# A change to a kernel

A Trainium2 kernel in Tile. Each change is traced through the code before it is run; then its result is given, and at the end why.

## The inputs

From the reference program:

~~~python
kernel_name = 'mk_conv_preact_d2_conv_nchw512_8a238e'
~~~

The reference program's inputs, by name, type and shape:

~~~text
x: float32 [8, 512, 32, 32]
L0_conv_cv1_w: float32 [512, 512, 1, 1]
L0_conv_cv1_bn: float32 [4, 512]
L0_conv_cv2_w: float32 [512, 1024, 1, 1]
L0_conv_cv2_bn: float32 [4, 512]
L0_conv_m_cv1_w: float32 [2, 256, 256, 3, 3]
L0_conv_m_cv1_bn: float32 [2, 4, 256]
L0_conv_m_qkv_w: float32 [2, 768, 256, 1, 1]
L0_conv_m_rw: float32 [2, 1, 4, 64, 1, 32]
L0_conv_m_rh: float32 [2, 1, 4, 64, 32, 1]
L0_conv_m_cv2_w: float32 [2, 256, 256, 1, 1]
L0_conv_m_cv2_bn: float32 [2, 4, 256]
L1_conv_conv: float32 [512, 512, 1, 1]
L1_conv_S: float32 [512, 16]
L1_conv_T: float32 [512, 16]
~~~

## The kernel

This version passes the check below. Parts that the changes do not touch are left out, as marked.

~~~python
from contextlib import ExitStack
import concourse.bass as bass
import concourse.tile as tile
from concourse import mybir
from concourse.bass import ts
from concourse.masks import make_identity
from concourse._compat import with_exitstack
F32 = mybir.dt.float32
AF = mybir.ActivationFunctionType
ALU = mybir.AluOpType
AX = mybir.AxisListType
PSUM = bass.MemoryType.PSUM
P = 128
NB = 8
CT = 4
IT = 2
F = 32
HW = F * F
HALF = 512
NBLK = 2
HD = 64
NG = 16
KT = 8
NGR = 17
BN_CV1, BN_CV2, BN_M1, BN_M2, BN_ALL = 0, 4, 8, 12, 16
@with_exitstack
def conv_preact_kernel(ctx: ExitStack, tc: tile.TileContext, x, cv1, cv2, mcv1, qkv, mcv2, bn, rw, rh, conv, s_in, t_in, out):
    nc = tc.nc
    stt = nc.vector.scalar_tensor_tensor
    def pool(name, bufs, **kw):
        return ctx.enter_context(tc.tile_pool(name=name, bufs=bufs, **kw))
# ... lines 32 to 42 stand in the diff
    wt = pool("wt", 3)
    ps_l = pool("ps_l", 1, space=PSUM)
    ps_m = pool("ps_m", 1, space=PSUM)
    ps_o = pool("ps_o", 1, space=PSUM)
    ps_f = pool("ps_f", 3, space=PSUM)
    def pair(p, tag, name):
        return p.tile([P, 2, HALF], F32, tag=tag, name=name)
    def bank(name):
        return ps_f.tile([P, HALF], F32, tag="bank", name=name)
    def half_tile(name):
        return tp.tile([P, HALF], F32, tag="t", name=name)
    def flat(t):
        return t.rearrange("p a b -> p (a b)")
    def load(dst, src):
        nc.sync.dma_start(out=dst, in_=src)
    def weights(name, shape, src):
        t = wp.tile([P, *shape], F32, tag="w", name=name)
        load(t, src)
        return t
    bn_sb = const.tile([P, 4, BN_ALL], F32, name="bn_sb")
    s_sb = const.tile([P, 2, CT, NG], F32, name="s_sb")
    rw_sb = const.tile([P, NBLK, IT, F], F32, name="rw_sb")
    rh_sb = const.tile([P, NBLK, IT, F], F32, name="rh_sb")
    w_m1 = [[dram.tile([P, IT, IT, 3, P], F32, name=f"w_m1_{i}_{r}") for r in range(6)] for i in range(NBLK)]
    w_l1 = [dram.tile([P, CT, 256], F32, name=f"w_l1_{c}") for c in range(2)]
    r_dram = [dram.tile([P, IT, HW], F32, name=f"r_{i}") for i in range(NBLK)]
    y_dram = [[dram.tile([P, IT, HW], F32, name=f"y_{n}_{j}") for j in range(4)] for n in range(NB)]
    x2_dram = [dram.tile([P, 2, CT, HALF], F32, name=f"x2_{n}") for n in range(NB)]
# ... lines 71 to 79 left out
    nc.gpsimd.affine_select(out=g3, in_=g3, pattern=[[-16, 8], [0, 16]], compare_op=ALU.is_ge, fill=0.0, base=0, channel_multiplier=1)
    nc.gpsimd.affine_select(out=g3, in_=g3, pattern=[[16, 8], [0, 16]], compare_op=ALU.is_ge, fill=0.0, base=15, channel_multiplier=-1)
    ybuf = const.tile([P, IT, F + 4, F], F32, name="ybuf")
    nc.vector.memset(ybuf, 0.0)
    planes = [const.tile([P, NGR, F + 2], F32, name=f"plane{j}") for j in range(4)]
# ... lines 85 to 87 left out
    def y_rows(c, h):
        return ybuf[:, c, 1 + 16 * h : 17 + 16 * h].rearrange("p r x -> p (r x)")
    bn_s = const.tile([P, BN_ALL], F32, name="bn_s")
    bn_b = const.tile([P, BN_ALL], F32, name="bn_b")
    def bn_silu(dst, src, col):
        nc.scalar.activation(dst, src, AF.Silu, bias=bn_b[:, col : col + 1], scale=bn_s[:, col : col + 1])
    class GroupNorm:
        def __init__(self, name):
            self.name = name
            self.st = small.tile([P, CT, 2, 6], F32, tag="st", bufs=3, name=f"st_{name}")
        def stats(self, k, h, src):
            nc.vector.bn_stats(self.st[:, k, h], src)
        def mean(self):
            self.mv = small.tile([P, CT, 2], F32, tag="mv", name=f"mv_{self.name}")
            for k in range(CT):
                nc.vector.bn_aggr(self.mv[:, k], self.st[:, k].rearrange("p h s -> p (h s)"))
            ps = bank(f"gm_{self.name}")
            nc.tensor.matmul(ps[:, :CT], gmat, self.mv[:, :, 0], start=True, stop=True)
            self.gm = small.tile([P, CT], F32, tag="gm", name=f"gms_{self.name}")
            nc.vector.tensor_copy(self.gm, ps[:, :CT])
            self.d = small.tile([P, CT], F32, tag="gd", name=f"gd_{self.name}")
            nc.vector.tensor_tensor(self.d, self.mv[:, :, 0], self.gm, ALU.subtract)
            nc.vector.tensor_tensor(self.d, self.d, self.d, ALU.mult)
            nc.vector.tensor_tensor(self.d, self.d, self.mv[:, :, 1], ALU.add)
        def var(self):
            ps = bank(f"gv_{self.name}")
            nc.tensor.matmul(ps[:, :CT], gmat, self.d, start=True, stop=True)
            v = small.tile([P, CT], F32, tag="gv", name=f"gvs_{self.name}")
            nc.vector.tensor_scalar_add(v, ps[:, :CT], 1e-5)
            self.rstd = small.tile([P, CT], F32, tag="gr", name=f"gr_{self.name}")
            nc.gpsimd.tensor_tensor(self.rstd, v, mhalf[:, :CT], ALU.pow)
            self.off = small.tile([P, CT], F32, tag="go", name=f"go_{self.name}")
            stt(self.off, self.gm, -1.0, self.rstd, ALU.mult, ALU.mult)
        def apply(self, k, dst, src):
            nc.vector.tensor_scalar(dst, src, self.rstd[:, k : k + 1], self.off[:, k : k + 1], ALU.mult, ALU.add)
    def accumulate(ps, terms):
        for n, (w, moving) in enumerate(terms):
            nc.tensor.matmul(ps, w, moving, start=(n == 0), stop=(n == len(terms) - 1))
            if n % 2 and n < len(terms) - 1:
                yield 1.72
        yield 1.72 if len(terms) % 2 == 0 else 0.86
# ... lines 129 to 161 stand in the diff
            groups = ybuf.rearrange("p c r x -> p (c r x)").rearrange("p (g r x) -> p g r x", r=4, x=F)
            d = [groups[:, 0:NGR, r] for r in range(4)] + [groups[:, 1 : NGR + 1, r] for r in range(2)]
            def temp(nm):
                return wt.tile([P, NGR, F], F32, tag="wt", name=f"{nm}_{name}")
            def plane():
                plane_count[0] += 1
                return planes[plane_count[0] % 4]
            def inner(u):
                return u[:, :, 1 : F + 1]
            def product(r, u):
                w = weights(f"w_m1_{name}_{r}", (IT, IT, 3, P), w_m1[i][r])
                ps = bank(f"m1_{name}_{r}")
                terms = [(c, dx) for c in range(IT) for dx in range(3)]
                for co in range(IT):
                    for j, (c, dx) in enumerate(terms):
                        nc.tensor.matmul(
                            ps[:, ts(co, 256)].rearrange("p (t x) -> p t x", x=F),
                            w[:, co, c, dx],
                            u[:, 9 * c : 9 * c + 8, dx : dx + F],
                            start=(j == 0),
                            stop=(j == len(terms) - 1),
                        )
                        if j % 3 == 2 and (co, j) != (1, 5):
# ... lines 185 to 196 stand in the diff
            u1, u2 = plane(), plane()
            nc.vector.tensor_tensor(inner(u1), a, b, ALU.add)
            nc.vector.tensor_tensor(inner(u2), a, b, ALU.subtract)
            a, b = temp("a2"), temp("b2")
            nc.vector.tensor_tensor(a, d[4], d[2], ALU.subtract)
            nc.vector.tensor_tensor(b, d[3], d[1], ALU.subtract)
            u3, u4 = plane(), plane()
            stt(inner(u3), b, 2.0, a, ALU.mult, ALU.add)
            stt(inner(u4), b, -2.0, a, ALU.mult, ALU.add)
            yield from product(1, u1)
            nc.scalar.copy(mm[:, 0], self.ps)
            yield from product(2, u2)
            u0, u5 = plane(), plane()
            nc.gpsimd.tensor_tensor(inner(u0), d[0], d[2], ALU.subtract)
            nc.gpsimd.tensor_tensor(inner(u5), d[5], d[3], ALU.subtract)
            stt(inner(u0), inner(u0), 4.0, a, ALU.mult, ALU.add)
            stt(inner(u5), b, -4.0, inner(u5), ALU.mult, ALU.add)
            nc.vector.tensor_tensor(ss[:, 0], mm[:, 0], self.ps, ALU.add)
            nc.vector.tensor_tensor(dd[:, 0], mm[:, 0], self.ps, ALU.subtract)
            yield from product(3, u3)
            nc.scalar.copy(mm[:, 1], self.ps)
            yield from product(4, u4)
            nc.vector.tensor_tensor(ss[:, 1], mm[:, 1], self.ps, ALU.add)
            nc.vector.tensor_tensor(dd[:, 1], mm[:, 1], self.ps, ALU.subtract)
            stt(y[1], tx(dd[:, 1]), 2.0, tx(dd[:, 0]), ALU.mult, ALU.add)
            stt(y[2], tx(ss[:, 1]), 4.0, tx(ss[:, 0]), ALU.mult, ALU.add)
            nc.vector.tensor_tensor(ss[:, 0], ss[:, 0], ss[:, 1], ALU.add)
            stt(dd[:, 0], dd[:, 1], 8.0, dd[:, 0], ALU.mult, ALU.add)
            yield from product(0, u0)
            nc.vector.tensor_tensor(y[0], tx(self.ps), tx(ss[:, 0]), ALU.add)
            yield from product(5, u5)
            nc.vector.tensor_tensor(y[3], tx(self.ps), tx(dd[:, 0]), ALU.add)
            for co in range(IT):
                bn_silu(z[:, co], z[:, co], BN_M1 + IT * i + co)
# ... lines 231 to 242 stand in the diff
                        yield from accumulate(
                            ps, [(w[:, c, ts(IT * sel + hp, P)], z[:, c, ts(h, HALF)]) for c in range(IT)]
                        )
# ... lines 246 to 267 stand in the diff
            w = weights(f"w_m2_{name}", (IT, 256), mcv2[i])
            q = self.q
            for h in range(2):
                res = pair(gr, "gr", f"res_{name}_{h}")
                load(res, y_dram[n][1 + i][:, :, ts(h, HALF)])
                for co in range(IT):
                    ps = bank(f"m2_{name}_{co}_{h}")
                    yield from accumulate(ps, [(w[:, c, ts(co, P)], q[:, c, ts(h, HALF)]) for c in range(IT)])
                    t = half_tile(f"m2s_{name}_{co}_{h}")
                    bn_silu(t, ps, BN_M2 + IT * i + co)
# ... lines 278 to 292 stand in the diff
                for c in range(2):
                    co = 2 * cp + c
                    w = weights(f"w_cv2_{n}_{h}_{co}", (2 * CT, P), cv2[co])
                    ps = bank(f"cv2_{n}_{h}_{co}")
                    yield from accumulate(ps, [(w[:, k], ys[k // 2][:, k % 2]) for k in range(2 * CT)])
                    t = half_tile(f"cv2s_{n}_{h}_{co}")
                    bn_silu(t, ps, BN_CV2 + co)
# ... lines 300 to 333 stand in the diff
            lg = pair(ps_l, "lg", f"lg_{self.name}_{t}")
# ... lines 335 to 341 stand in the diff
            self.st.append(st)
            if t == 1:
                self.mx = pair(one, "mx", f"mx_{self.name}")
                nc.vector.tensor_tensor(flat(self.mx), flat(self.st[0]), flat(lg), ALU.max)
            elif t > 1:
                nc.vector.tensor_tensor(flat(self.mx), flat(self.mx), flat(lg), ALU.max)
        def top(self):
            self.nm = small.tile([P, 2, 4], F32, tag="nm", name=f"nm_{self.name}")
            for h in range(2):
                mt = bank(f"mt_{self.name}_{h}").rearrange("p (c i) -> p c i", i=P)
                for c in range(4):
                    nc.tensor.transpose(mt[:, c], self.mx[:, h, ts(c, P)], ident)
                nc.vector.tensor_reduce(self.nm[:, h], mt, AX.X, ALU.max, negate=True)
        def spread(self):
            self.mb = pair(ps_m, "mb", f"mb_{self.name}")
            for h in range(2):
                for c in range(4):
                    nc.tensor.transpose(self.mb[:, h, ts(c, P)], self.nm[:, h, c : c + 1].to_broadcast([P, P]), ident)
        def soften(self, t):
            st = flat(self.st[t])
            nc.vector.tensor_tensor(st, st, flat(self.mb), ALU.add)
            nc.scalar.activation(st, st, AF.Exp)
            if t == 1:
                self.acc = pair(one, "acc", f"sum_{self.name}")
                nc.gpsimd.tensor_tensor(flat(self.acc), flat(self.st[0]), st, ALU.add)
            elif t > 1:
                nc.gpsimd.tensor_tensor(flat(self.acc), flat(self.acc), st, ALU.add)
        def values(self, t):
# ... lines 370 to 379 stand in the diff
                )
        def finish(self):
            den = bank(f"den_{self.name}")
            for h in range(2):
                nc.tensor.matmul(den[HD * h : HD * h + HD], ones[:, :HD], self.acc[:, h], start=True, stop=True)
            rb = small.tile([P, HALF], F32, tag="rb", bufs=1, name=f"rb_{self.name}")
            nc.vector.reciprocal(rb, den)
            nc.vector.tensor_tensor(self.q[:, self.hp, ts(self.half, HALF)], self.po, rb, ALU.mult)
    def small_parameters():
        nc.scalar.dma_start(out=bn_sb, in_=bn)
        nc.scalar.dma_start(out=rw_sb, in_=rw)
        nc.scalar.dma_start(out=rh_sb, in_=rh)
        nc.scalar.dma_start(out=s_sb[:, 0], in_=s_in)
        nc.scalar.dma_start(out=s_sb[:, 1], in_=t_in)
        nc.vector.tensor_scalar_add(bn_b, bn_sb[:, 3], 1e-3)
        nc.gpsimd.tensor_tensor(bn_s, bn_b, mhalf, ALU.pow)
        nc.vector.tensor_tensor(bn_s, bn_s, bn_sb[:, 0], ALU.mult)
        nc.vector.tensor_tensor(bn_b, bn_sb[:, 2], bn_s, ALU.mult)
        nc.vector.tensor_tensor(bn_b, bn_sb[:, 1], bn_b, ALU.subtract)
    def positions(i):
        for hp in range(IT):
            t = pair(stp, "st", f"r_{i}_{hp}")
            nc.gpsimd.tensor_tensor(
                flat(t).rearrange("p (r c) -> p r c", c=F),
                rw_sb[:, i, hp].unsqueeze(1).to_broadcast([P, F, F]),
                rh_sb[:, i, hp].unsqueeze(2).to_broadcast([P, F, F]),
                ALU.add,
            )
            load(r_dram[i][:, hp], flat(t))
    def transform_weights(i):
        for co in range(IT):
            def piece(nm):
                return flat(pair(stp, "st", f"{nm}_{i}_{co}"))[:, : IT * 3 * P]
            w0, w1, w2 = (piece(f"raw{dy}") for dy in range(3))
            for dy, t in enumerate((w0, w1, w2)):
                load(t, mcv1[i, co, dy])
            a, e, g1, c, f, g3 = (piece(nm) for nm in ("ga", "ge", "g1", "gc", "gf", "g3"))
            nc.scalar.mul(a, w1, 1.0 / 6.0)
            nc.gpsimd.tensor_tensor(e, w0, w2, ALU.add)
            stt(g1, e, -1.0 / 6.0, a, ALU.mult, ALU.subtract)
            stt(e, e, -1.0 / 6.0, a, ALU.mult, ALU.add)
            nc.scalar.mul(a, w0, 0.25)
            nc.scalar.mul(c, w1, 1.0 / 12.0)
            stt(f, w0, 0.25, w2, ALU.mult, ALU.add)
            stt(g3, f, 1.0 / 6.0, c, ALU.mult, ALU.add)
            stt(f, f, 1.0 / 6.0, c, ALU.mult, ALU.subtract)
            for r, t in enumerate((a, g1, e, g3, f, w2)):
                load(w_m1[i][r][:, co].rearrange("p c t o -> p (c t o)"), t)
    def last_weights():
        weff = [pair(stp, "st", f"weff_{j}") for j in range(2)]
        for j in range(2):
            load(weff[j], conv[:, 2 * j : 2 * j + 2])
        scr = flat(pair(stp, "st", "scr")).rearrange("p (a k g) -> p a k g", a=8, g=NG)
        gi = scr[:, 0]
        gi_i = scr[:, 7].bitcast(mybir.dt.int32)
        nc.gpsimd.iota(gi_i, pattern=[[0, 2 * CT], [1, NG]], base=-NG, channel_multiplier=0)
# ... lines 436 to 438 left out
        cols = small.tile([P, 4, 2 * CT], F32, tag="cols", bufs=1, name="cols")
# ... lines 440 to 446 left out
        nc.vector.tensor_reduce(rsum, e, AX.X, ALU.add)
# ... lines 448 to 455 left out
        oht = pair(stp, "st", "oht")[:NG]
        for a in range(2):
            ps = bank(f"oht_{a}")
            for k in range(CT):
                nc.tensor.transpose(ps[:NG, ts(k, P)], oh[:, CT * a + k], ident)
            nc.vector.tensor_copy(oht[:, a], ps[:NG])
        for k in range(CT):
            ps = bank(f"mask_{k}")
            nc.tensor.matmul(ps, oht[:, 1, ts(k, P)], oht[:, 0], start=True, stop=True)
            wk = weff[k // 2][:, k % 2]
            stt(wk, wk, gain[:, CT + k : CT + k + 1], ps, ALU.mult, ALU.mult)
        tri = small.tile([P, P], F32, tag="tri", bufs=1, name="tri")
        nc.gpsimd.affine_select(
            out=tri, in_=ones, pattern=[[1, P]], compare_op=ALU.is_gt, fill=0.0, base=0, channel_multiplier=-1
        )
        rank = small.tile([P, CT], F32, tag="rank", bufs=1, name="rank")
        for k in range(CT):
            ps = bank(f"rank_{k}")
            terms = [(ones, lower[:, CT + c]) for c in range(CT)] + [(ones, oh[:, CT + c]) for c in range(k)]
            terms.append((tri, oh[:, CT + k]))
            for n, (w, rhs) in enumerate(terms):
                nc.tensor.matmul(ps[:, :NG], w, rhs, start=(n == 0), stop=(n == len(terms) - 1))
            nc.vector.tensor_tensor(e[:, k], ps[:, :NG], oh[:, CT + k], ALU.mult)
        nc.vector.tensor_reduce(rank, e[:, :CT], AX.X, ALU.add)
        io = pair(stp, "st", "io")
        io_i = io[:, 1].bitcast(mybir.dt.int32)
        nc.gpsimd.iota(io_i, pattern=[[1, HALF]], base=0, channel_multiplier=0)
        nc.vector.tensor_copy(io[:, 0], io_i)
        perm = [pair(stp, "st", f"perm_{j}") for j in range(2)]
        for k in range(CT):
            nc.vector.tensor_scalar(perm[k // 2][:, k % 2], io[:, 0], rank[:, k : k + 1], None, ALU.is_equal)
        w1 = [pair(stp, "st", f"w1_{j}") for j in range(2)]
        for o in range(CT):
            ps = bank(f"w1_{o}")
            for k in range(CT):
                nc.tensor.matmul(
                    ps, perm[k // 2][:, k % 2, ts(o, P)], weff[k // 2][:, k % 2], start=(k == 0), stop=(k == CT - 1)
                )
            nc.vector.tensor_copy(w1[o // 2][:, o % 2], ps)
        for i in range(CT):
            ps = bank(f"w2_{i}")
            for k in range(CT):
                nc.tensor.matmul(
                    ps, w1[k // 2][:, k % 2, ts(i, P)], perm[k // 2][:, k % 2], start=(k == 0), stop=(k == CT - 1)
                )
            t = half_tile(f"wl_{i}")
            nc.vector.tensor_scalar(t, ps, gain[:, i : i + 1], None, ALU.mult)
            for c in range(2):
                load(w_l1[c][:, i], t[:, ts(c, 256)])
    images = [Image(n) for n in range(NB)]
    slots = []
# ... lines 507 to 610 stand in the diff
    from concourse.bass_utils import run_bass_kernel_spmd
    a = {k: np.asarray(v) for k, v in inputs.items()}
    def tiled(w):
        w = w.reshape(*w.shape[:-2], -1, P, w.shape[-1])
        return np.swapaxes(w, -3, -2)
    def bn_cols(p):
        return p.reshape(4, -1, P).transpose(2, 0, 1)
    def halves(w):
        return w.reshape(P, -1, 2, 256).transpose(2, 0, 1, 3)
    m1, m2 = a["L0_conv_m_cv1_bn"], a["L0_conv_m_cv2_bn"]
    bns = [a["L0_conv_cv1_bn"], a["L0_conv_cv2_bn"], *m1, *m2]
    taps = a["L0_conv_m_cv1_w"].reshape(NBLK, IT, P, IT, P, 3, 3).transpose(0, 1, 5, 4, 3, 6, 2)
    arrays = {
        "x": a["x"].reshape(NB, 2, 2, P, HW).transpose(0, 1, 3, 2, 4),
        "cv1": halves(tiled(a["L0_conv_cv1_w"][:, :, 0, 0].T)),
        "cv2": a["L0_conv_cv2_w"][:, :, 0, 0].reshape(CT, P, 2 * CT, P).transpose(0, 3, 2, 1),
        "mcv1": taps.reshape(NBLK, IT, 3, P, IT * 3 * P),
        "qkv": tiled(a["L0_conv_m_qkv_w"][:, :, :, 0, 0].transpose(0, 2, 1)),
        "mcv2": tiled(a["L0_conv_m_cv2_w"][:, :, :, 0, 0].transpose(0, 2, 1)),
        "bn": np.concatenate([bn_cols(p) for p in bns], axis=2),
        "rw": a["L0_conv_m_rw"].reshape(NBLK, IT, P, F).transpose(2, 0, 1, 3),
        "rh": a["L0_conv_m_rh"].reshape(NBLK, IT, P, F).transpose(2, 0, 1, 3),
# ... lines 633 to 638 left out
    for name, v in arrays.items():
        v = np.ascontiguousarray(v)
        given[f"in_{name}"] = v
        args.append(nc.dram_tensor(f"in_{name}", v.shape, mybir.dt.from_np(v.dtype), kind="ExternalInput").ap())
    args.append(nc.dram_tensor("out_0", (NB, 2, P, 2, HW), F32, kind="ExternalOutput").ap())
# ... lines 644 to 646 left out
    return r.results[0]["out_0"].transpose(0, 1, 3, 2, 4).reshape(NB, 512, F, F)
~~~

## The check

Each version is built for the chip and then run in the instruction-level simulator with its race detector on. The run must end, and the outputs must be finite and agree with the reference within bounds. A version can fail by a data race, a semaphore race, a deadlock, NaN or inf, wrong values, a read of memory that it has not written, or a refusal by the build. The simulator fills memory that was never written with NaN and refuses most reads of bytes that still belong to an earlier tile. Tile gives a tile its slot at its first write; tiles of one tag take their slots in the order in which the code first writes them, while other ready work may be reordered; a deadlock over slots is found when the kernel is built.

## Change 1, to the kernel above

~~~diff
--- before.py
+++ after.py
@@ -32,11 +32,13 @@
     const = pool("const", 1)
     dram = pool("dram", 1, space=bass.MemoryType.DRAM)
     small = pool("small", 2)
-    qkvp = pool("qkvp", 2)
+    qp = pool("qp", 2)
+    kp_ = pool("kvp", 3)
     stp = pool("stp", 9)
     one = pool("one", 1)
     wp = pool("wp", 4)
     gx = pool("gx", 4)
+    wm = pool("wm", 1)
     gy = pool("gy", 4)
     gr = pool("gr", 2)
     tp = pool("tp", 3)
@@ -129,33 +131,37 @@
     class Image:
         def __init__(self, n):
             self.n = n
-        def load_x(self):
-            n = self.n
-            self.gn0 = GroupNorm(f"a{n}")
-            self.xs = {}
+        def load_x(self, h):
+            tiles = []
+            for kp in range(2):
+                t = pair(gx, "gx", f"x_{self.n}_{h}_{kp}")
+                load(t, x[self.n, kp, :, :, ts(h, HALF)])
+                tiles.append(t)
+            return tiles
+        def measure_x(self):
+            self.gn0 = GroupNorm(f"a{self.n}")
             for h in range(2):
-                for kp in range(2):
-                    t = pair(gx, "gx", f"x_{n}_{h}_{kp}")
-                    load(t, x[n, kp, :, :, ts(h, HALF)])
+                for kp, t in enumerate(self.load_x(h)):
                     for k in range(2):
                         self.gn0.stats(2 * kp + k, h, t[:, k])
-                    self.xs[h, kp] = t
-        def norm_x(self):
-            self.gn0.mean()
-            self.gn0.var()
-            for (h, kp), t in self.xs.items():
+        def norm_x(self, tiles):
+            for kp, t in enumerate(tiles):
                 for k in range(2):
                     self.gn0.apply(2 * kp + k, t[:, k], t[:, k])
-        def conv1(self, cp):
+        def conv1(self, h, tiles, order=(1, 0)):
             n = self.n
-            w = weights(f"w_cv1_{n}_{cp}", (CT, 256), cv1[cp])
-            for h in range(2):
+            for cp in order:
+                w = weights(f"w_cv1_{n}_{h}_{cp}", (CT, 256), cv1[cp])
                 for co in range(IT):
                     ps = bank(f"cv1_{n}_{cp}_{co}_{h}")
-                    yield from accumulate(ps, [(w[:, k, ts(co, P)], self.xs[h, k // 2][:, k % 2]) for k in range(CT)])
-                    dst = half_tile(f"y0_{n}_{co}_{h}") if cp == 0 else y_rows(co, h)
-                    bn_silu(dst, ps, BN_CV1 + IT * cp + co)
-                    load(y_dram[n][cp][:, co, ts(h, HALF)], dst)
+                    yield from accumulate(ps, [(w[:, k, ts(co, P)], tiles[k // 2][:, k % 2]) for k in range(CT)])
+                    t = half_tile(f"y0_{n}_{cp}_{co}_{h}")
+                    bn_silu(t, ps, BN_CV1 + IT * cp + co)
+                    load(y_dram[n][cp][:, co, ts(h, HALF)], t)
+        def load_y(self):
+            assert self.halves == 2
+            for c in range(IT):
+                load(ybuf[:, c, 1 : F + 1].rearrange("p r x -> p (r x)"), y_dram[self.n][1][:, c])
         def conv3(self, i):
             n = self.n
             name = f"{n}_{i}"
@@ -185,12 +191,12 @@
                             yield 1.33
                 yield 1.33
                 self.ps = ps
-            z = self.z = qkvp.tile([P, IT, HW], F32, tag="z", bufs=1, name=f"z_{name}")
+            z = self.z = qp.tile([P, IT, HW], F32, tag="z", bufs=1, name=f"z_{name}")
             y4 = z.rearrange("p c (t j x) -> p (c t) j x", j=4, x=F)
             y = [y4[:, :, j] for j in range(4)]
             def tx(ap):
                 return ap.rearrange("p (g x) -> p g x", x=F)
-            mm, ss, dd = (pair(gx, "gx", f"{q}_{name}") for q in ("mm", "ss", "dd"))
+            mm, ss, dd = (pair(wm, q, f"{q}_{name}") for q in ("mm", "ss", "dd"))
             a, b = temp("a"), temp("b")
             stt(a, d[2], -4.0, d[4], ALU.mult, ALU.add)
             stt(b, d[1], -4.0, d[3], ALU.mult, ALU.add)
@@ -231,12 +237,15 @@
         def project(self, i):
             name = f"{self.n}_{i}"
             z = self.z
-            self.q = qkvp.tile([P, IT, HW], F32, tag="q", name=f"q_{name}")
-            self.k = qkvp.tile([P, IT, HW], F32, tag="k", name=f"k_{name}")
-            self.v = qkvp.tile([P, KT, 256], F32, tag="v", name=f"v_{name}")
-            load(self.k, r_dram[i])
+            self.q = qp.tile([P, IT, HW], F32, tag="q", name=f"q_{name}")
+            self.k, self.v = [], []
             w = weights(f"w_qkv_{name}", (IT, 768), qkv[i])
             for hp in range(IT):
+                k = kp_.tile([P, HW], F32, tag="k", name=f"k_{name}_{hp}")
+                v = kp_.tile([P, KT, P], F32, tag="v", name=f"v_{name}_{hp}")
+                self.k.append(k)
+                self.v.append(v)
+                load(k, r_dram[i][:, hp])
                 for sel in (1, 0):
                     for h in range(2):
                         ps = bank(f"qk_{name}_{hp}_{sel}_{h}")
@@ -246,22 +255,21 @@
                         if sel == 0:
                             nc.scalar.mul(self.q[:, hp, ts(h, HALF)], ps, HD**-0.5)
                         else:
-                            dst = self.k[:, hp, ts(h, HALF)]
+                            dst = k[:, ts(h, HALF)]
                             nc.vector.tensor_tensor(dst, ps, dst, ALU.add)
-                if hp == 0:
-                    for j2 in range(KT // 2):
-                        ps = bank(f"v_{name}_{j2}")
-                        for j in range(2):
-                            for c in range(IT):
-                                nc.tensor.matmul(
-                                    ps[:, ts(j, 256)],
-                                    z[:, c, ts(2 * j2 + j, P)],
-                                    w[:, c, 512:768],
-                                    start=(c == 0),
-                                    stop=(c == IT - 1),
-                                )
-                        yield 1.77
-                        nc.scalar.copy(flat(self.v[:, 2 * j2 : 2 * j2 + 2]), ps)
+                for j4 in range(2):
+                    ps = bank(f"v_{name}_{hp}_{j4}")
+                    for j in range(4):
+                        for c in range(IT):
+                            nc.tensor.matmul(
+                                ps[:, ts(j, P)],
+                                z[:, c, ts(4 * j4 + j, P)],
+                                w[:, c, 512 + P * hp : 512 + P * hp + P],
+                                start=(c == 0),
+                                stop=(c == IT - 1),
+                            )
+                    yield 1.77
+                    nc.scalar.copy(v[:, 4 * j4 : 4 * j4 + 4].rearrange("p j c -> p (j c)"), ps)
         def conv_m2(self, i):
             n = self.n
             name = f"{n}_{i}"
@@ -278,15 +286,17 @@
                     dst = y_rows(co, h) if i == 0 else res[:, co]
                     nc.vector.tensor_tensor(dst, res[:, co], t, ALU.add)
                     load(y_dram[n][2 + i][:, co, ts(h, HALF)], dst)
-        def conv2(self, h):
+        def load_ys(self, h):
+            tiles = []
+            for j in range(4):
+                t = pair(gy, "gy", f"y_{self.n}_{h}_{j}")
+                load(t, y_dram[self.n][j][:, :, ts(h, HALF)])
+                tiles.append(t)
+            return tiles
+        def conv2(self, h, ys):
             n = self.n
             if h == 0:
                 self.gn1 = GroupNorm(f"b{n}")
-            ys = []
-            for j in range(4):
-                t = pair(gy, "gy", f"y_{n}_{h}_{j}")
-                load(t, y_dram[n][j][:, :, ts(h, HALF)])
-                ys.append(t)
             for cp in range(2):
                 res = pair(gr, "gr", f"xr_{n}_{h}_{cp}")
                 load(res, x[n, cp, :, :, ts(h, HALF)])
@@ -300,34 +310,35 @@
                     nc.vector.tensor_tensor(res[:, c], res[:, c], t, ALU.add)
                     self.gn1.stats(co, h, res[:, c])
                 load(x2_dram[n][:, h, 2 * cp : 2 * cp + 2], res)
-        def norm_x2(self):
-            self.gn1.mean()
-            self.gn1.var()
-        def last(self, h):
+        def load_x2(self, h):
+            tiles = []
+            for kp in range(2):
+                t = pair(gy, "gy", f"x2_{self.n}_{h}_{kp}")
+                load(t, x2_dram[self.n][:, h, 2 * kp : 2 * kp + 2])
+                tiles.append(t)
+            return tiles
+        def norm_x2(self, tiles):
+            for kp, t in enumerate(tiles):
+                for k in range(2):
+                    self.gn1.apply(2 * kp + k, t[:, k], t[:, k])
+        def last(self, h, xn):
             n = self.n
-            x2, xn = [], []
-            for kp in range(2):
-                t = pair(gy, "gy", f"x2_{n}_{h}_{kp}")
-                load(t, x2_dram[n][:, h, 2 * kp : 2 * kp + 2])
-                u = pair(gy, "gy", f"xn_{n}_{h}_{kp}")
-                for k in range(2):
-                    self.gn1.apply(2 * kp + k, u[:, k], t[:, k])
-                x2.append(t)
-                xn.append(u)
             for cp in range(2):
+                res = pair(gr, "gr", f"x2r_{n}_{h}_{cp}")
+                load(res, x2_dram[n][:, h, 2 * cp : 2 * cp + 2])
                 w = weights(f"w_l1_{n}_{h}_{cp}", (CT, 256), w_l1[cp])
                 for c in range(2):
                     ps = bank(f"l1_{n}_{h}_{2 * cp + c}")
                     yield from accumulate(ps, [(w[:, k, ts(c, P)], xn[k // 2][:, k % 2]) for k in range(CT)])
-                    nc.vector.tensor_tensor(x2[cp][:, c], ps, x2[cp][:, c], ALU.add)
-                load(out[n, cp, :, :, ts(h, HALF)], x2[cp])
+                    nc.vector.tensor_tensor(res[:, c], ps, res[:, c], ALU.add)
+                load(out[n, cp, :, :, ts(h, HALF)], res)
     class Unit:
         def __init__(self, im, i, hp, half):
             self.name = f"{im.n}_{i}_{hp}_{half}"
             self.im, self.hp, self.half = im, hp, half
             self.st, self.mx = [], None
         def begin(self):
-            self.q, self.k, self.v = self.im.q, self.im.k, self.im.v
+            self.q, self.k, self.v = self.im.q, self.im.k[self.hp], self.im.v[self.hp]
         def logits(self, t):
             if t == 0:
                 self.begin()
@@ -335,7 +346,7 @@
             for h in range(2):
                 r = slice(HD * h, HD * h + HD)
                 nc.tensor.matmul(
-                    lg[:, h], self.k[r, self.hp, ts(t, P)], self.q[r, self.hp, ts(self.half, HALF)], start=True, stop=True
+                    lg[:, h], self.k[r, ts(t, P)], self.q[r, self.hp, ts(self.half, HALF)], start=True, stop=True
                 )
             st = pair(stp, "st", f"st_{self.name}_{t}")
             nc.scalar.copy(flat(st), flat(lg))
@@ -370,10 +381,9 @@
             if t == 0:
                 self.po = ps_o.tile([P, HALF], F32, tag="po", name=f"po_{self.name}")
             for h in range(2):
-                c0 = P * self.hp + HD * h
                 nc.tensor.matmul(
                     self.po[HD * h : HD * h + HD],
-                    self.v[:, t, c0 : c0 + HD],
+                    self.v[:, t, ts(h, HD)],
                     self.st[t][:, h],
                     start=(t == 0),
                     stop=(t == KT - 1),
@@ -507,104 +517,228 @@
     for p in range(0, NB, 2):
         slots += [(images[p], 0), (images[p + 1], 0), (images[p], 1), (images[p + 1], 1)]
     units = [Unit(im, i, hp, half) for im, i in slots for hp in range(IT) for half in range(2)]
-    def run(g):
-        for _ in g:
+    class Clock:
+        def __init__(self):
+            self.now, self.due = 0.0, []
+        def at(self, delay, f):
+            self.due.append((self.now + delay, f))
+        def tick(self, us):
+            self.now += us
+            while self.due and min(d for d, _ in self.due) <= self.now:
+                j = min(range(len(self.due)), key=lambda j: self.due[j][0])
+                self.due.pop(j)[1]()
+        def run(self, g):
+            for us in g:
+                self.tick(us)
+        def flush(self):
+            for _, f in sorted(self.due, key=lambda d: d[0]):
+                f()
+            self.due.clear()
+    clock = Clock()
+    class Item:
+        def __init__(self):
+            self.ready = 0.0
+            self.tiles = None
+            self.past = set()
+        def blocked(self):
+            return False
+        def early(self):
             pass
-    def background(im):
-        yield 28.0, im.conv2(0)
-        yield 28.0, im.conv2(1)
-        def tail(h):
-            if h == 0:
-                im.norm_x2()
-            yield from im.last(h)
-        yield 14.0, tail(0)
-        yield 14.0, tail(1)
-    queue = []
+        def setup(self):
+            pass
+    class First(Item):
+        def __init__(self, im, h):
+            super().__init__()
+            self.im, self.h = im, h
+        def early(self):
+            if self.h == 0:
+                self.im.measure_x()
+                clock.at(9.0, self.im.gn0.mean)
+                clock.at(13.0, self.im.gn0.var)
+                self.im.normed = clock.now + 13.0
+        def setup(self):
+            self.tiles = self.im.load_x(self.h)
+            wait = max(5.0, self.im.normed + 0.5 - clock.now)
+            clock.at(wait, lambda: self.im.norm_x(self.tiles))
+            self.ready = clock.now + wait + 3.0
+        def body(self):
+            yield from self.im.conv1(self.h, self.tiles)
+            self.im.halves = self.h + 1
+    class Second(Item):
+        def __init__(self, im, h):
+            super().__init__()
+            self.im, self.h = im, h
+        def setup(self):
+            self.tiles = self.im.load_ys(self.h)
+        def body(self):
+            yield from self.im.conv2(self.h, self.tiles)
+            if self.h == 1:
+                clock.at(7.0, self.im.gn1.mean)
+                clock.at(11.0, self.im.gn1.var)
+                self.im.normed = clock.now + 11.0
+                self.im.measured = True
+    class Last(Item):
+        def __init__(self, im, h):
+            super().__init__()
+            self.im, self.h = im, h
+        def blocked(self):
+            return not hasattr(self.im, "measured")
+        def setup(self):
+            self.tiles = self.im.load_x2(self.h)
+            wait = max(5.0, self.im.normed + 0.5 - clock.now)
+            clock.at(wait, lambda: self.im.norm_x2(self.tiles))
+            self.ready = clock.now + wait + 3.0
+        def body(self):
+            return self.im.last(self.h, self.tiles)
+    class Background:
+        def __init__(self):
+            self.items, self.cur, self.prepared, self.begun = [], None, 0, 0
+            self.first = 0
+        def add(self, *items):
+            self.items += items
+        def prepare(self):
+            for j, stage in ((self.first + 1, "early"), (self.first, "early"), (self.first, "setup")):
+                if j < len(self.items):
+                    it = self.items[j]
+                    if stage not in it.past and not (stage == "setup" and it.blocked()):
+                        it.past.add(stage)
+                        getattr(it, stage)()
+        def take(self, us, force=False, wait=False):
+            done = 0.0
+            while done < us:
+                if self.cur is None:
+                    self.prepare()
+                    if self.first == len(self.items):
+                        return
+                    it = self.items[self.first]
+                    if "setup" not in it.past or (clock.now < it.ready and not force):
+                        if not wait:
+                            return
+                        done += 0.5
+                        yield 0.5
+                        continue
+                    if clock.now < it.ready:
+                        clock.flush()
+                    self.first += 1
+                    self.cur = (it, it.body())
+                    self.prepare()
+                it, g = self.cur
+                cost = next(g, None)
+                if cost is None:
+                    self.cur = None
+                    continue
+                done += cost
+                yield cost
+    bg = Background()
     def call(f, *a):
         f(*a)
         return
         yield
     def slot_filler(s):
-        todo = []
-        if s + 1 < len(slots):
-            im, i = slots[s + 1]
-            if i == 0:
-                todo += [(0.0, call(im.load_x)), (0.0, call(im.norm_x))]
-                todo += [(14.0, im.conv1(1)), (14.0, im.conv1(0))]
-            else:
-                todo += [(7.0, im.conv_m2(0))]
-        if s > 0 and slots[s - 1][1] == 1:
-            im = slots[s - 1][0]
-            todo.append((7.0, im.conv_m2(1)))
-            queue.extend(background(im))
-        if s + 1 < len(slots):
-            im, i = slots[s + 1]
-            todo += [(32.0, im.conv3(i)), (21.0, im.project(i))]
-        needed = sum(c for c, _ in todo)
+        prev = slots[s - 1] if s else (None, 0)
+        nxt = slots[s + 1] if s + 1 < len(slots) else (None, 0)
+        todo, needed = [], 0.0
+        def add(us, g):
+            nonlocal needed
+            todo.append((us, g))
+            needed += us
+        im, i = nxt
+        if im and i == 0:
+            add(0.0, call(im.load_y))
+        add(8.0, bg.take(8.0))
+        if im and i == 1:
+            add(7.0, im.conv_m2(0))
+            add(9.0, bg.take(9.0))
+        if prev[1] == 1:
+            add(7.0, prev[0].conv_m2(1))
+            add(0.0, call(lambda: bg.add(*(cls(prev[0], h) for cls in (Second, Last) for h in range(2)))))
+        if im:
+            add(32.0, im.conv3(i))
+            add(7.0, bg.take(7.0))
+            add(21.0, im.project(i))
+        rest = SHARE - needed if im else 1e3
+        if rest > 0:
+            todo.append((rest if im else 84.0, bg.take(rest, wait=True)))
         total = sum(c for c, _ in todo)
-        target = 116.0 if s < len(slots) - 1 else 1e9
-        extra = []
-        while queue and total + queue[0][0] <= target + 10.0:
-            c, g = queue.pop(0)
-            extra.append((c, g))
-            total += c
-        if s + 1 < len(slots) and slots[s + 1][1] == 1 and extra:
-            todo[1:1] = extra[:1]
-            todo += extra[1:]
-            needed += extra[0][0]
-        else:
-            todo += extra
         return needed, total, todo
+    SHARE = 103.0
     small_parameters()
-    images[0].load_x()
+    im = images[0]
+    im.measure_x()
+    tiles = im.load_x(0)
     transform_weights(0)
-    images[0].norm_x()
-    run(images[0].conv1(1))
-    run(images[0].conv1(0))
+    im.gn0.mean()
+    im.gn0.var()
+    im.norm_x(tiles)
+    bg.add(*(First(m, h) for m in images[1:] for h in range(2)))
+    clock.run(im.conv1(0, tiles))
+    tiles = im.load_x(1)
+    im.norm_x(tiles)
+    clock.run(im.conv1(1, tiles))
+    im.halves = 2
+    im.load_y()
     positions(0)
+    clock.run(bg.take(28.0, force=True))
+    clock.run(im.conv3(0))
     last_weights()
-    run(images[0].conv3(0))
     transform_weights(1)
     positions(1)
-    run(images[0].project(0))
+    clock.run(bg.take(7.0, force=True))
+    clock.run(im.project(0))
     for t in range(KT):
         units[0].logits(t)
+    before = None
     for s in range(len(slots)):
         needed, total, todo = slot_filler(s)
         state = {"done": 0.0}
         def filler():
-            for _, g in todo:
+            for us, g in todo:
+                start = state["done"]
                 for cost in g:
+                    clock.tick(cost)
                     state["done"] += cost
                     yield
+                state["done"] = max(state["done"], start + us)
         fill = filler()
         def advance(share):
-            goal = max(share * total, min(1.0, share / 0.72) * needed + 0.1)
+            goal = max(share * total, min(1.0, share / 0.74) * needed + 0.1)
             while state["done"] < goal:
                 if next(fill, "end") == "end":
                     break
-        steps = 4 * (KT + 2)
+        steps = 4 * (KT + 2.5)
         for j in range(4):
             u = units[4 * s + j]
             nxt = units[4 * s + j + 1] if 4 * s + j + 1 < len(units) else None
-            base = j * (KT + 2)
+            base = j * (KT + 2.5)
             u.top()
+            clock.tick(0.9)
             advance((base + 1) / steps)
+            if before:
+                before.finish()
             u.spread()
+            clock.tick(1.8)
+            advance((base + 2) / steps)
             for t in range(KT):
-                advance((base + 1.5 + t) / steps)
-                u.soften(t)
-                u.values(t)
+                if t:
+                    u.values(t - 1)
+                    clock.tick(1.0)
                 if nxt:
                     nxt.logits(t)
-            u.finish()
-            advance((base + KT + 2) / steps)
+                    clock.tick(1.05)
+                u.soften(t)
+                advance((base + 3 + t) / steps)
+            u.values(KT - 1)
+            clock.tick(1.0)
+            advance((base + KT + 2.5) / steps)
+            before = u
         for _ in fill:
             pass
+    before.finish()
     im = images[NB - 1]
-    run(im.conv_m2(1))
-    for _, g in list(queue) + list(background(im)):
-        run(g)
+    clock.run(bg.take(7.0, force=True))
+    clock.run(im.conv_m2(1))
+    bg.add(*(cls(im, h) for cls in (Second, Last) for h in range(2)))
+    clock.run(bg.take(1e3, force=True))
 def kernel(**inputs):
     import numpy as np
     import concourse.bacc as bacc
~~~

### Trace

1. Inventory of the diff.
   - Pools: `qkvp` becomes `qp` (q 2 slots, z 1) and `kvp` (k and v, 3 slots each). `wm` (1 slot) takes mm/ss/dd out of tag "gx".
   - x path: `load_x(h)`, `measure_x`, `norm_x(tiles)`. `conv1` works per half and sends y1 to DRAM only; `load_y` fills `ybuf`.
   - `project`: k is [P, 1024] and v is [P, 8, 128], one of each per hp. v banks hold four 128-column groups.
   - `conv2`, `last`: tiles come in as arguments, x2 is normalised in place, and the residual is read again into "gr".
   - Units: k and v are indexed by hp.
   - Scheduling: `Clock`, `Background`, new filler. `values` trails by one, `finish` moves into the next unit, and `nxt.logits(t)` precedes `soften(t)`.

2. SBUF space, in bytes per partition. qp 24576, kvp 24576, stp 36864, one 8192, wp 4×6144=24576, gx 16384, wm 12288, gy 16384, gr 8192, tp 6144, wt 3×2176=6528: 184704. Printed const: 256+512+512+512+9216+4×2312+128 = 20384, giving 205088. `ident`, `ones`, `gmat`, `mhalf` are created in left-out lines; their uses imply about 1600. Printed small: st 576, mv 64, five small tags 160, nm 64, rb 2048, cols 128, tri 512, rank 16 = 3568. Sum about 210256, plus some 300 if each tile is rounded to 32 bytes. Usable is about 208 KiB = 212992 by the Trainium skill's SBUF page. About 2.4 KB remains. The change itself adds 57344 → 49152+12288, that is +4096. It fits on the printed lines, with a thin margin.

3. PSUM: lg 2, mb 2, po 1, bank 3 = 8 banks, unchanged. Could suspended generators exhaust the three? A paused `bg.take` holds one, a paused `conv3` or `project` a second, and `top`, `finish`, `mean` use the third and free it each time. `last_weights` after `bg.take(28.0)` has two left and needs one at a time.

4. v groups: `ps[:, ts(j, P)]` with c innermost. Each group's two matmuls finish before the next `start=True`. Clearing the bank's bits then touches no open group, and data stays. Columns `512 + P*hp` match the old `c0 = P*hp + HD*h` with `ts(h, HD)`.

5. Who fills `ybuf`? `load_y` asserts `halves == 2`. Image 1: `conv1` costs 4×3.44 = 13.76 per half, 27.52 for two. `take(28.0, force=True)` still has done < 28, calls `next` again, the body returns and sets halves to 2, and First(2,0) gives one yield. Slot 0 passes the assert. Slot 3 needs image 2 and slot 4 image 3; background work by then is about 35+50+43+43 = 171, some 12 items. The destination rows 1..32 are contiguous, and `conv_m2(0)` still writes `y_rows` after the previous image's `conv3` is traced.

6. Normalisation timing. First(1,0): mean at +9, var +13, norm +13.5, ready +16.5; force flushes all three sorted by time. When it starts, at T, image 2 is measured with var at T+13, while First(1,1) normalises at T+5. The two "gr"/"go" slots therefore suffice. Last: `blocked` until `measured`; mean +7, var +11, norm at least +11.5. At the end of the kernel, force flushes in the same order. `rstd` exists before each `apply`.

7. "gx", 4 slots: two tiles in use, image n+1's four measuring tiles rotate through the other two, then First(n,1) takes two. "gy", 4 slots: when Second(n,0) starts, `prepare` traces four loads for Second(n,1) while the first four are still to be read. Is this a cycle? Releasing them needs the body's matmuls, weights, banks, half tiles and "gr" tiles, none of which depend on the waiting loads. Other ready work proceeds, so it is closed by independence.

8. "st", 9 slots. u holds 8 and `nxt.logits(0)` takes the ninth. At t=1 `values(0)` is traced, then `nxt.logits(1)` wants u.st[0]'s slot; but `soften(1)`, traced later, reads it in `flat(self.st[0])` for `acc`. The copy into st must wait for that add. The add needs exp of st[1], mb, and acc's slot (released by `before.finish()`, already traced). None depends on the waiting copy: the exp on ScalarE is other ready work and can be scheduled ahead. At t=2 the slot of st[1] has all its readers traced, `soften(1)` and `values(1)`. At t=7, st[6] likewise. This is a stall but no cycle.

9. Deferred `finish`. po: `before.finish()` precedes `values(0)` of u. mx is read in `top` before `nxt.logits(1)` rewrites it. Does `conv_m2` read q before the last unit's result? That unit (hp 1, half 1) is finished after `advance(1/42)` of the next slot. The goal there is about 2.4 to 2.8. If `bg.take(8.0)` yields nothing, the same `next(fill)` runs into `conv_m2`, but only as far as its first yield: h=0, columns 0..511. Done then becomes 9.72, and advancing stops. Unit (1, half 0) was finished in the preceding j=3. The h=1 reads are traced after `before.finish()`.

10. q slots: in slot 1 `conv_m2(0)` of image 0 comes before project(0,1), and in slot 3 `conv_m2(1)` of image 0 before project(2,0). Two suffice, and no retired q is read again.

11. k/v slots: slot s holds hp0 and hp1, and project for s+1 puts hp0 in the third. Its hp1 needs hp0 of s released, whose last values are traced by share 0.5. hp1 of project starts near done 57 of 103 in slot 0, share about 0.55, and later in others. In j=3, `nxt.logits(0)` comes after share 33.5/42 = 0.798, goal at least `needed + 0.1`. Overshoots of the takes (about 0.6+1.3+1.6 in slot 1) may leave project some 3 µs short. What is missing is then the hp1 v part; the next slot's first unit is hp 0 and reads only k[0], v[0] and q's hp 0. The slot-end drain completes the rest.

12. DRAM data: `load_ys` runs only after `bg.add`, which follows `conv_m2(1)`; for image 7 also at the end. x2 is loaded after both halves' stores are traced. `last` adds the untouched residual from `x2_dram`. In the last slot `take(rest)` returns when the list is empty, so there is no endless loop.

13. Weighing. The riskiest access is the st slot taken before `soften(1)`, closed by the independence of the exp and acc instructions from the waiting copy; next is q's half 1, closed by `conv_m2` yielding after half 0's first group. The space margin near 2.4 KB rests partly on left-out lines. No fault was found; the forecast is that the version passes.

Verdict before the run: it passes the check (chance of passing: 80 in 100).

### Result

The version passed the check. It also gave the right result on a Trainium2 chip.

## Why change 1 passed

A near version deadlocked:

~~~text
DeadlockException: Deadlock detected!
Tile gm_a3_633 (needed by I-634, InstMatmult from kernel.py::105) is waiting for a slot of tag 'bank' of pool 'ps_f' (bufs=3); all of that tag's slots are held by cv1_2_1_0_0_580, m1_0_0_1_601, m1_0_0_2_621.
Tile mm_0_0_584 (needed by I-618, InstTensorCopy from kernel.py::210) is waiting for a slot of tag 'gx' of pool 'gx' (bufs=4); all of that tag's slots are held by x_2_0_0_513, x_2_0_1_515, x_2_1_0_574, x_2_1_1_576.
Tile w_m1_0_0_5_714 (needed by I-715, InstDMACopy from kernel.py::57) is waiting for a slot of tag 'w' of pool 'wp' (bufs=4); all of that tag's slots are held by w_cv1_2_0_1_578, w_m1_0_0_0_698, w_m1_0_0_3_653, w_m1_0_0_4_677.
[cut]
~~~

From that version to this one (the hunks that bear on the fault; 15 others are left out):

~~~diff
--- before.py
+++ after.py
@@ -33,9 +33,11 @@
     dram = pool("dram", 1, space=bass.MemoryType.DRAM)
     small = pool("small", 2)
-    qkvp = pool("qkvp", 2)
+    qp = pool("qp", 2)
+    kp_ = pool("kvp", 3)
     stp = pool("stp", 9)
     one = pool("one", 1)
     wp = pool("wp", 4)
     gx = pool("gx", 4)
+    wm = pool("wm", 1)
     gy = pool("gy", 4)
     gr = pool("gr", 2)
@@ -189,10 +192,10 @@
                 yield 1.33
                 self.ps = ps
-            z = self.z = qkvp.tile([P, IT, HW], F32, tag="z", bufs=1, name=f"z_{name}")
+            z = self.z = qp.tile([P, IT, HW], F32, tag="z", bufs=1, name=f"z_{name}")
             y4 = z.rearrange("p c (t j x) -> p (c t) j x", j=4, x=F)
             y = [y4[:, :, j] for j in range(4)]
             def tx(ap):
                 return ap.rearrange("p (g x) -> p g x", x=F)
-            mm, ss, dd = (pair(gx, "gx", f"{q}_{name}") for q in ("mm", "ss", "dd"))
+            mm, ss, dd = (pair(wm, q, f"{q}_{name}") for q in ("mm", "ss", "dd"))
             a, b = temp("a"), temp("b")
             stt(a, d[2], -4.0, d[4], ALU.mult, ALU.add)
~~~

The easiest place to break is `conv3(0)`, traced while background work is suspended. `clock.run(bg.take(28.0, force=True))` runs both halves of image 1 (27.52), then enters `First(2,0)` for one yield. At that point one bank is half accumulated, image 2's half-0 tiles still have readers, and `prepare` has already loaded half 1: all four "gx" slots are taken.

In the near version `mm, ss, dd` also came from "gx". The message names `mm_0_0_584` waiting on exactly `x_2_0_0`, `x_2_0_1`, `x_2_1_0`, `x_2_1_1`. Without `mm`, the copy out of product 1 cannot run, so `m1_0_0_1` and `m1_0_0_2` keep two banks and `cv1_2_1_0_0` the third. `gm_a3` then waits for a bank, and likely so do the later `cv1` groups that would release the x tiles. That closes the cycle; the weight wait is probably a consequence.

The passing line is `pair(wm, q, ...)` with `wm = pool("wm", 1)`: each of the three tags has its own slot. The products drain, two banks keep turning, and the suspended `conv1` can resume. The deciding rule comes from the code and the message: a tile needed to free one tag must not wait on slots freed only by later work that needs that first tag, unless other slots of that first tag keep turning. The near version gave no program, so it has no chip behaviour.

The trace in hindsight. The forecast was right. Step 3 (a suspended take holds one bank, leaving two) and step 7 (image 3's measuring tiles rotate through two "gx" slots, then the half-1 tiles take them) decide it, but neither says that moving `mm`, `ss`, `dd` out of "gx" prevents the cycle; step 13 ranks the st slot as riskiest instead.

Step 6 is false: "First(1,1) normalises at T+5". The forced `flush` does not advance `now`, so `normed + 0.5 - now` is 13.5 and it normalises at T+13.5.

Step 2 rests on left-out const tiles; the build settles that they fit. The pass also settles the st stall of step 8 and the "gy" preload of step 7.

To carry over. When generators are suspended in the middle of work and interleaved, list at each suspension which slots of every shared tag are held and whether releasing them needs work traced later. Give the scratch of the foreground stage its own tag if its banks cannot drain without it and suspended work can hold all slots of the shared tag.
